# A change to a kernel

A Trainium2 kernel in raw Bass. Each change is traced through the code before it is run; then its result is given, and at the end why.

## The inputs

From the reference program:

~~~python
kernel_name = 'mk_xattn_ffn_d1_seqx_r4_ca4cc9'
~~~

The reference program's inputs, by name, type and shape:

~~~text
x: float32 [2, 512, 256]
ctx_1024: float32 [2, 1024, 256]
L0_xattn_W_Q: float32 [256, 256]
L0_xattn_b_Q: float32 [256]
L0_xattn_W_K: float32 [256, 256]
L0_xattn_b_K: float32 [256]
L0_xattn_W_V: float32 [256, 256]
L0_xattn_b_V: float32 [256]
L0_xattn_W_O: float32 [256, 256]
L0_xattn_b_O: float32 [256]
L0_ffn_router_w: float32 [8, 256]
L0_ffn_router_bias: float32 [8]
L0_ffn_sw1: float32 [256, 512]
L0_ffn_sw3: float32 [256, 512]
L0_ffn_sw2: float32 [512, 256]
L0_ffn_ew1: float32 [8, 256, 256]
L0_ffn_ew2: float32 [8, 256, 256]
~~~

## The kernel

This version passes the check below. Parts that the changes do not touch are left out, as marked.

~~~python
from contextlib import ExitStack
import concourse.bass as bass
from concourse import mybir
F32 = mybir.dt.float32
F32R = mybir.dt.float32r
BF16 = mybir.dt.bfloat16
I32 = mybir.dt.int32
ALU = mybir.AluOpType
ACT = mybir.ActivationFunctionType
AX = mybir.AxisListType
P = 128
B, S, T, D = 2, 512, 1024, 256
NH, DK = 16, 16
NE, HS = 8, 512
HT = HS // P
N = 512
KT = D // P
GH = 4
NG = B * NH // GH
HG = NH // GH
QT = S // P
KP = T // P // 2
UG = GH * KP
NU = NG * UG
H_FIRST = 9
LEAD = 22
TERMS = 3
HP = P // 2
RSTEP = HP // DK
BIAS_ROW = TERMS
ZERO_ROW = BIAS_ROW + 2 * RSTEP
DVE_ENDS = 6
WARM = 16
EPS = 1e-5
PARTS_RING = 6
SLOTS = 3
PR = 8
EARLY = NE
NTL = EARLY + NE + 9
XW = D + 1
XV = 8
NQ = (NTL + 1) // 2
SHARED = EARLY // 2
YR = 6
EW = 8
EXPERT = 2048
LOADS = ((0, 2), (2, 4), (4, EARLY), (8, 10), (10, 12), (12, 18), (18, NTL))
def xattn_ffn(nc, x, ctxT, wqT, wkT, wvT, woP, smalls, bias_rows, sw1, sw3, sw2, ew1, ew2, out):
    splits = [("w", 0), ("c", 0, 0), ("c", 0, 1), ("w", 1), ("w", 2), ("c", 1, 0), ("c", 1, 1)]
    jobs = [("K", 0, 0, 0), ("T", 0, 0, 0), ("T", 0, 1, 0), ("K", 0, 0, 1), ("Q", 0, 0, 0)]
    jobs += [("K", 0, 1, 0), ("K", 0, 1, 1), ("Q", 0, 1, 0)]
    jobs += [("V", 0, i, 0) for i in range(4)] + [("T", 1, 0, 0), ("T", 1, 1, 0)]
    for m in range(2):
        jobs += [("K", 1, m, 0), ("K", 1, m, 1), ("Q", 1, m, 0)]
    jobs += [("V", 1, i, 0) for i in range(4)]
    NJ = len(jobs)
    kq_jobs = [j for j in jobs if j[0] in "KQ"]
    kq_of = {j: c for c, j in enumerate(kq_jobs)}
    def job_frees(i, upto):
        return sum(1 for n in range(upto) if n % 4 == i)
    def around_unit(n):
        todo = []
        if n >= 4:
            q = n // 4 - 1
            if q < NU // 4:
                todo += [("pv", q, n % 4 // 2, n % 2)]
        big, r = n // UG, n % UG
        if r == 11 and big + 1 < NG:
            todo += [("negmax", big + 1)]
        g = big - 1
        if 0 <= g < NG:
            if r == 3:
                todo += [("evac", g)]
            if r == (11 if g < DVE_ENDS else 6) and g < NG - 1:
                todo += [("recip", g)]
            if g == DVE_ENDS and r == 11:
                todo += [("sums", g)]
            if g == DVE_ENDS and r == 12:
                todo += [("norm", g)]
        g = big - 2
        if 0 <= g < DVE_ENDS:
            if r == 5:
                todo += [("sums", g)]
            if r == 9:
                todo += [("norm", g)]
        if n == (HG + 1) * UG + 13:
            todo += [("oproj_part", 0, i // 2, i % 2) for i in range(2 * HG - 2)] + [("oproj", 0)]
        i = n - (NG - 1) * UG - H_FIRST
        if 0 <= i < 8:
            todo += [("h_part", 0, i // KT, i % KT) if i < 4 else ("oproj_part", 1, i // 2 - 2, i % 2)]
        r = n - (NG - 2) * UG
        if 1 <= r <= 4:
            todo += [("stats2", 0, r - 1)]
        if r == 5:
            todo += [("var2", 0)]
        if r == 9:
            todo += [("norm2", 0)]
        if r == 12:
            todo += [("xpose2", 0)]
        if 14 <= r <= 15:
            todo += [("logits", 0, r - 14)]
        if r == 16:
            todo += [("turn_logits", 0)]
        for at, kind in ((18, ("router", 0)), (20, ("choose", 0, 0)), (20, ("choose", 0, 1)), (22, ("rank", 0)),
                         (23, ("place", 0, 0)), (23, ("place", 0, 1)), (29, ("experts", 0)), (30, ("gates", 0))):
            if r == at:
                todo += [kind]
        return todo
    steps = [("stats", 0), ("rstd", 0), ("split", 0), ("split", 1), ("norm1", 0), ("split", 2), ("split", 3)]
    steps += [("job", 0), ("job", 1), ("job", 2), ("mid", 0), ("mid", 1), ("mid", 2), ("job", 3), ("mid", 3)]
    steps += [("job", 4), ("mid", 4), ("split", 4), ("job", 5), ("mid", 5), ("stats", 1), ("rstd", 1)]
    steps += [("job", 6), ("mid", 6), ("job", 7), ("mid", 7), ("norm1", 1), ("job", 8), ("job", 9)]
    steps += [("split", 5), ("split", 6), ("job", 10)]
    beside_max = {0: [11], 2: [12, 13], 4: [14], 6: [15], 8: [16], 10: [17], 12: [18], 13: [19],
                  15: [20], 17: [21], 19: [22], 21: [23]}
    for m in range(LEAD):
        steps.append(("max", m))
        steps += [("job", n) for n in beside_max.get(m, [])]
        if m == 3:
            steps += [("mid", 12), ("mid", 13)]
        if m == UG + 1:
            steps.append(("negmax", 0))
    steps.append(("clear",))
    for n in range(NU + 6):
        if n < NU:
            steps.append(("unit", n, n + LEAD if n + LEAD < NU else None))
        steps += around_unit(n)
    pairs = [(tb, k) for tb in range(2) for k in range(HT)]
    steps += [("oproj_part", 1, 2, 0), ("turn_sums",), ("recip", NG - 1), ("oproj_part", 1, 2, 1), ("sums", NG - 1)]
    steps += [("h", 0), ("norm", NG - 1), ("h_up", 0), ("h_lo", 0), ("h_part", 1, 0, 0), ("h_part", 1, 0, 1)]
    steps += [("h_part", 1, 1, 0), ("oproj", 1), ("h_part", 1, 1, 1), ("h", 1), ("h_part", 2, 0, 0), ("h_part", 2, 0, 1)]
    steps += [("stats2", 1, t) for t in range(4)] + [("var2", 1), ("h_part", 2, 1, 0), ("tx", 0), ("tx_lo", 0)]
    steps += [("h_part", 2, 1, 1), ("h", 2), ("h_up", 1), ("gelu_table",), ("th", 0), ("norm2", 1), ("tx", 1)]
    steps += [("tx_lo", 1), ("tt", 0), ("h_up", 2), ("xpose2", 1), ("th", 1), ("tt_lo", 0), ("tx", 2), ("h_lo", 1)]
    steps += [("exp_table",)] + [("logits", 1, 0), ("logits", 1, 1), ("turn_logits", 1), ("router", 1), ("silu_table",), ("ty", 0)]
    steps += [("tt", 1), ("h_part", 3, 0, 0), ("h_part", 3, 0, 1), ("h_part", 3, 1, 0), ("h_part", 3, 1, 1)]
    steps += [("choose", 1, 0), ("choose", 1, 1), ("tx_lo", 2), ("tt_lo", 1), ("rank", 1), ("h", 3), ("gelu_table",)]
    steps += [("th", 2), ("place", 1, 0), ("place", 1, 1), ("ty", 1), ("h_up", 3), ("tx", 3), ("tx_lo", 3), ("tt", 2)]
    steps += [("tt_lo", 2), ("silu_table",), ("h_mm", 4), ("h", 4), ("gelu_table",), ("h_lo", 2), ("h_lo", 3), ("th", 3)]
    steps += [("ty", 2), ("y", 0, 0), ("h_up", 4), ("y", 0, 1), ("experts", 1), ("tt", 3), ("add_y", 0, 0), ("tt_lo", 3)]
    steps += [("y", 0, 2), ("y", 0, 3), ("silu_table",), ("ty", 3), ("add_y", 0, 1), ("h_lo", 4), ("gates", 1)]
    steps += [("h_mm", 5), ("h", 5), ("h_up", 5), ("h_lo", 5), ("h_mm", 6), ("h", 6), ("tx", 4), ("gelu_table",), ("tx_lo", 4)]
    steps += [("h_up", 6), ("tx", 5), ("th", 4), ("tx_lo", 5), ("h_lo", 6)]
    for q in range(6, NQ + 3):
        for kind, r in (("tx", q), ("th", q - 1), ("tt", q - 2), ("ty", q - 3)):
            if SHARED <= r < NQ:
                steps.append((kind, r))
                if kind in ("tx", "tt"):
                    steps.append((kind + "_lo", r))
        if 0 <= q - NQ + 1 < 4:
            steps.append(("combine", 0, q - NQ + 1))
    steps.append(("silu_table",))
    steps += [("h_mm", 7), ("h", 7), ("h_up", 7), ("h_lo", 7)]
    steps += [("y_part", k) for k in range(HT)] + [("add_y", 1, 0), ("add_y", 1, 1)]
    steps += [("combine", 1, t) for t in range(4)]
    def tiles_of(q):
        return range(2 * q, min(2 * q + 2, NTL))
    def width(q):
        return D * len(tiles_of(q))
    ring_at = {}
    for st in steps:
        if st[0] == "unit" and st[2] is not None:
            ring_at[("max", st[2])] = len(ring_at)
        if st[0] in ("max", "xpose2", "rank") or st == ("negmax", 0) or st[0] == "h_mm":
# ... lines 165 to 176 left out
    for st in steps:
# ... lines 178 to 182 left out
    ALL_TILES = len(tile_at)
    def tiles_upto(n):
        return tile_at[("score", n, 1)] + 1
    NSW = 6
    NCH = NSW + 2 * NE
# ... lines 188 to 191 left out
    def chunk_src(c):
        if c < NSW:
            return sw_src[c]
        q = (c - NSW) // 2 % NE
        return (ew1, ew2)[(c - NSW) % 2][q].rearrange("(k p) n -> p k n", p=P)
    with ExitStack() as ctx:
        def sb(name, shape, dt):
            return ctx.enter_context(nc.sbuf_tensor(name, shape, dt))
        def sem(name):
            return ctx.enter_context(nc.semaphore(name))
        psum = ctx.enter_context(nc.psum_tensor("psum", [P, 8, N], F32))
        bank = [psum[:, i, :] for i in range(8)]
        acc = bank[3]
        x_sb = sb("x_sb", [P, 8, D], F32)
        EWT = sb("EWT", [P, 2 * NE, 1024], F32R)
        R1 = EWT[:, 0:8, :]
        SWH = sb("SWH", [P, NSW, 1024], F32R)
        WH = sb("WH", [P, 10, N], F32R)
        XT = sb("XT", [P, 8, N], F32R)
        PB = sb("PB", [P, PR, 2 * N], F32)
        VA = sb("VA", [P, B, 8, NH, DK + 1], F32)
        S2 = sb("S2", [P, 4, 1024], F32R)
        slots = [(t[:, i:i + 2, :], t[:, i + 2:i + 4, :]) for t, i in ((EWT, 12), (S2, 0), (EWT, 8))]
        QS = [q.rearrange("p a b -> p (a b)").rearrange("p (j t) -> p j t", j=GH) for q, _ in slots]
        KS = [k.rearrange("p a b -> p (a b)").rearrange("p (j t) -> p j t", j=GH) for _, k in slots]
        RAW = sb("RAW", [P, 2, N], F32)
        TMP = sb("TMP", [P, 3, N], F32)
        RU = sb("RU", [P, N], F32R)
# ... lines 220 to 226 left out
        ident = sb("ident", [P, P], F32)
        identb = sb("identb", [P, P], BF16)
        identr = sb("identr", [P, P], F32R)
        selr = sb("selr", [P, P], F32R)
        sel = sb("sel", [P, P], F32)
# ... lines 232 to 258 left out
        WK, WQ, WV = 0, 1, 2
# ... lines 260 to 262 left out
        U = [TMP[:, 0, :], TMP[:, 1, :]]
        RC = TMP[:, 2, :]
# ... lines 265 to 275 left out
        def rows_of(lo, hi):
            return xgp[:, lo - XV:hi - XV] if XV <= lo < XV + 10 else xgv[:, lo % (XV + 10):(hi - 1) % (XV + 10) + 1]
# ... lines 278 to 281 left out
        yk = PB[:, 0:4, 0:N].rearrange("p t (k n) -> p t k n", k=2)
        work = [xnf[:, 4 * (1 - b) * XW:4 * (2 - b) * XW] for b in range(B)]
        lower = sb("lower", [P, P], BF16)
        ones = identb
        before = sb("before", [P, NE, NE], F32)
        steps128 = sb("steps128", [P, 4], F32)
        rows128 = sb("rows128", [P, NE + 1], F32)
        spare = sb("spare", [P, NTL], F32)
        ids = sb("ids", [P, 2 * B, 4], F32)
        column = sel
        kept = va[0][:, XV * XW:]
        gk = kept[:, 0:16].rearrange("p (b k t) -> p b k t", b=B, k=2)
        pos = kept[:, 16:32].bitcast(I32).rearrange("p (b i) -> p b i", b=B)
        texp = kept[:, 32:49].bitcast(I32)
        sidx = kept[:, 49:49 + NTL].bitcast(I32)
        left, left_row = kept[:, 74:82], kept[:, 82:90]
        both_b = kept[:, 92:108].bitcast(BF16).rearrange("p (t e) -> p t e", e=NE)
        rt = [w[:, 0:10 * 4 * NE].rearrange("p (i t e) -> p i t e", i=10, e=NE) for w in work]
        qs_d = [nc.dram_tensor(f"qs_d{m}", (B, 2, 2, DK, GH, N) if m == 0 else (B, 2, DK, 2, GH, N), F32,
                               kind="Internal").ap() for m in range(2)]
        xs_d = nc.dram_tensor("xs_d", (NTL * P, XW), F32, kind="Internal").ap()
        ys_d = nc.dram_tensor("ys_d", (NTL * P + 2 * B * S, D), F32, kind="Internal").ap()
        ks_d = [nc.dram_tensor(f"ks_d{m}", (B, 2, 2, 2, DK, GH, N) if m == 0 else (B, 2, 2, DK, 2, GH, N), F32,
                               kind="Internal").ap() for m in range(2)]
        ld_x = [sem(f"ld_x{b}") for b in range(B)]
        ld_ctx = [sem(f"ld_ctx{i}") for i in range(3)]
        ld_w = [sem(f"ld_w{w}") for w in range(3)]
        ld_wo = sem("ld_wo")
        ld_small = sem("ld_small")
        ld_rows = sem("ld_rows")
        consts = sem("consts")
        const_step = sem("const_step")
        one_row = sem("one_row")
        one_sum = sem("one_sum")
        ks_init = sem("ks_init")
        qs_init = sem("qs_init")
        acc_zero = sem("acc_zero")
        var_ready = sem("var_ready")
        rstd_guess = sem("rstd_guess")
        dve_chain = sem("dve_chain")
        xn_ready = sem("xn_ready")
        split_hi = sem("split_hi")
        w_lo = sem("w_lo")
        ctx_lo = [sem(f"ctx_lo{b}") for b in range(B)]
        pool_split = sem("pool_split")
        rw_split = sem("rw_split")
        pool_chain = sem("pool_chain")
        jobs_done = sem("jobs_done")
        job_free = [sem(f"job_free{i}") for i in range(4)]
        xt_hi = sem("xt_hi")
        kq_hi = sem("kq_hi")
        kq_full = sem("kq_full")
        kq_lo = sem("kq_lo")
        kq_stored = [sem(f"kq_stored{c}") for c in range(len(kq_jobs))]
        stk_loaded = [sem(f"stk_loaded{i}") for i in range(SLOTS)]
        bias_loaded = [sem(f"bias_loaded{i}") for i in range(2)]
        ring_full = sem("ring_full")
        ring_empty = [sem(f"ring_empty{i}") for i in range(2)]
        negm_ready = sem("negm_ready")
        scores_done = sem("scores_done")
        exp_done = sem("exp_done")
        pv_done = sem("pv_done")
        u_ready = sem("u_ready")
        a_hi = sem("a_hi")
        a_lo = sem("a_lo")
        bo_added = sem("bo_added")
        wraw_loaded = [sem(f"wraw_loaded{i}") for i in range(2)]
        w_split = sem("w_split")
        t2_hi = sem("t2_hi")
        rt_logits = sem("rt_logits")
        logits_done = sem("logits_done")
        logits_copied = sem("logits_copied")
        su_loaded = sem("su_loaded")
        su_recip = sem("su_recip")
        su_split = sem("su_split")
# ... lines 357 to 368 left out
        order_consts = sem("order_consts")
# ... lines 370 to 396 left out
        def ring_bank(st, i=0):
            return bank[4 + 2 * (ring_at[st] % 2) + i]
        def slot_empty(st):
            return ring_empty[ring_at[st] % 2]
        def freed(st):
            return ring_empty[ring_at[st] % 2], ring_at[st] // 2 + 1
        def h_bank(p, i):
            return bank[2 + i] if p == 1 else ring_bank(("h", p), i)
        def stack_count(g):
            return 16 * (3 * TERMS * (g // SLOTS + 1) + 2 * (g // SLOTS) + (2 if g % SLOTS else TERMS))
        def store_count(c):
            return 16 * (2 if kq_jobs[c][:3] == ("K", 1, 0) else 1)
        def ys_count(q):
            return 16 * sum(len(tiles_of(r)) for r in range(q + 1) if r % YR == q % YR)
        def kq_bias(kind, m):
            return bqk[:, m:m + 1] if kind == "Q" else bqk[:, 2 + m:3 + m]
        def wait_first_bias(eng):
            eng.wait_ge(*freed(("negmax", 0)))
            eng.wait_ge(stk_loaded[1], stack_count(1))
            eng.wait_ge(stk_loaded[2], 32)
        def bias_row(eng, g, r):
            c, row = r // 2, r % 2 * HP + BIAS_ROW + RSTEP * (r // 2)
            eng.dma_start(raw(QS[g % SLOTS][row:row + 1, :, :]), nrow[GH * c:GH * c + GH, :]).then_inc(bias_loaded[g % 2], 16)
        @block.sync
        def _(sp):
# ... lines 422 to 431 left out
            def wait_parts(c):
                n = jobs.index(kq_jobs[c])
                sp.wait_ge(job_free[n % 4], n // 4 + 1)
                if c >= PARTS_RING:
                    sp.wait_ge(kq_lo, c - PARTS_RING + 1)
# ... lines 437 to 450 left out
            def fill_first_stack(c):
                kind, b, m, tb = kq_jobs[c]
                if c == 0:
                    sp.wait_ge(ks_init, 1)
                    sp.wait_ge(qs_init, 1)
                wait_parts(c)
                src = raw(parts[c])
                for half in ((tb,) if kind == "K" else range(2)):
                    for r, term in enumerate((0, 0, 1) if kind == "K" else (0, 1, 0)):
                        dst = (KS if kind == "K" else QS)[0][half * HP + r:(half + 1) * HP:RSTEP, :, :]
                        sp.dma_start(raw(dst), src[0:HP, term, :]).then_inc(stk_loaded[0], 16)
            def copy_const_rows(s):
                for stk in (KS, QS):
                    sp.dma_start(raw(stk[s][BIAS_ROW::RSTEP, :, :]), raw(stk[0][BIAS_ROW::RSTEP, :, :]))\
                        .then_inc(stk_loaded[s], 16)
# ... lines 466 to 486 left out
            def load_bias(g):
                if g:
                    sp.wait_ge(exp_done, tile_at[("negmax", g)] + 1)
                else:
                    wait_first_bias(sp)
                for r in range(4) if g else range(2):
                    bias_row(sp, g, r)
            def load_chunk(c):
                if c == 0:
                    for done in range(len(kq_jobs) - PARTS_RING, len(kq_jobs)):
                        sp.wait_ge(kq_stored[done], store_count(done))
                if c >= 2:
                    sp.wait_ge(w_split, c - 1)
                dst = RAW[:, c % 2, :]
                if c >= 4:
                    dst = dst.rearrange("p (k n) -> p k n", k=2)
                sp.dma_start(dst, chunk_src(c)).then_inc(wraw_loaded[c % 2], 16)
# ... lines 504 to 516 left out
            def sums_out(g):
                sp.wait_ge(u_ready, g + 1)
                if g:
                    sp.wait_ge(su_recip, g)
                sp.dma_start(sums16[:, :], U[g % 2][DK::32, :]).then_inc(su_loaded, 16)
            def sums_in(g):
                sp.wait_ge(su_split, g + 1)
                if g:
                    done = ("sums", g - 1)
                    sp.wait_ge(*((scores_done, tile_at[done] + 1) if done in tile_at else (ring_full, ring_at[done] + 1)))
                for i in range(2):
                    sp.dma_start(raw(RU[DK + i::32, :]), raw(rsum_hl[:, i, :])).then_inc(ru_loaded, 16)
            def copy_x(b):
                sp.wait_ge(xn_ready, 12 + 4 * b)
                sp.wait_ge(pv_done, 4 * HG * KP * (b + 1))
                dst = xq[b].rearrange("p (t c) -> p t c", c=XW)
                sp.dma_start(dst[:, :, 0:D], xn[:, 4 * b:4 * b + 4, :]).then_inc(x_copied[b], 16)
            def fill_xs():
                sp.wait_ge(blank_ready, 1)
                src = blank.rearrange("p (o c) -> p o c", o=1).broadcast_to([P, NTL, XW])
                sp.dma_start(xs_d.rearrange("(n p) c -> p n c", p=P), src).then_inc(xs_filled, 16)
            def load_xs(i):
                lo, hi = LOADS[i]
                if lo == 0:
                    sp.wait_ge(xs_filled, 16)
                    sp.wait_ge(x_sorted[0], 16 * 2 * 4)
                if lo == EARLY:
                    sp.wait_ge(x_sorted[1], 16 * 2 * 4)
                if lo == XV + 10:
                    sp.wait_ge(x_lo, SHARED)
                sp.dma_start(rows_of(lo, hi), xs_d[lo * P:hi * P, :].rearrange("(n p) c -> p n c", p=P))\
                    .then_inc(xs_loaded[i], 16)
# ... lines 549 to 587 left out
        def _(pool):
            pool.memset(exp_in[:, :], 0.0).then_inc(exp_zero, 1)
            pool.memset(mhalf[:, :], -0.5).then_inc(const_step, 1)
            for t in (ident, identb, sel):
                pool.memset(t[:, :], 0.0).then_inc(const_step, 1)
            pool.memset(one_rows[:, :], 0.0).then_inc(const_step, 1)
            pool.wait_ge(const_step, 5)
            for k in range(4):
                pool.affine_select(out=one_rows[:, k:k + 1], in_=one_rows[:, k:k + 1], compare_op=ALU.not_equal,
                                   fill=1.0, base=-(HP * (k // 2) + BIAS_ROW + RSTEP * (k % 2)), pattern=[[0, 1]],
                                   channel_multiplier=1).then_inc(one_row, 1)
            for t in (ident, identb):
                pool.affine_select(out=t[:, :], in_=t[:, :], compare_op=ALU.not_equal, fill=1.0, base=0,
                                   pattern=[[-1, P]], channel_multiplier=1).then_inc(consts, 1)
            sv = sel[:, :].rearrange("p (a i) -> p a i", a=4)
            pool.affine_select(out=sv, in_=sv, compare_op=ALU.not_equal, fill=1.0, base=-DK,
                               pattern=[[-32, 4], [0, 32]], channel_multiplier=1).then_inc(const_step, 1)
            pool.wait_ge(const_step, 6)
            pool.affine_select(out=sv, in_=sv, compare_op=ALU.not_equal, fill=1.0, base=-DK - 1,
                               pattern=[[-32, 4], [0, 32]], channel_multiplier=1).then_inc(consts, 1)
            pool.memset(raw(RU[:, :]), 0.0).then_inc(ru_zero, 1)
            pool.wait_ge(consts, 3)
            pool.tensor_scalar(identr[:, :], ident[:, :], 1.0, 1.0, ALU.mult, ALU.mult).then_inc(consts_r, 1)
            pool.tensor_scalar(selr[:, :], sel[:, :], 1.0, 1.0, ALU.mult, ALU.mult).then_inc(consts_r, 1)
            pool.memset(VA[:, :, :, :, DK:DK + 1], 1.0).then_inc(consts, 1)
            for e in range(NE):
                pool.memset(desc[:, e:e + 1], float(NE - e)).then_inc(consts, 1)
            def guess_rstd(n, ts):
                pool.wait_ge(var_ready, n)
                pool.tensor_tensor(rstd0[:, ts], ve[:, ts], mhalf[:, :], ALU.pow).then_inc(rstd_guess, 1)
            for st in steps:
                if st[0] == "rstd":
                    guess_rstd(1 + st[1], slice(4 * st[1], 4 * st[1] + 4))
                elif st[0] == "job" and jobs[st[1]][0] in "KQ" and kq_of[jobs[st[1]]] >= PARTS_RING:
                    n, c = st[1], kq_of[jobs[st[1]]]
                    pool.wait_ge(kq_full, c - PARTS_RING + 1)
                    pool.wait_ge(job_free[n % 4], n // 4 + 1)
                    pool.tensor_tensor(parts[c % PARTS_RING][:, 1, :], kq_sum[c % 2],
                                       raw(parts[c % PARTS_RING][:, 0, :]), ALU.subtract).then_inc(kq_lo, 1)
# ... lines 627 to 634 left out
            def negated_maxima(g):
                hi, lo = nhl[:, g % 2, :, 0, :], nhl[:, g % 2, :, 1, :]
                nv = negm[:, g % 2].rearrange("p j q -> p q j")
                pool.wait_ge(*freed(("max", UG * g + UG - 1)))
                if g == 2:
                    pool.wait_ge(ring_full, ring_at[("negmax", 0)] + 1)
                elif g > 2:
                    pool.wait_ge(scores_done, tile_at[("negmax", g - 2)] + 1)
                pool.tensor_scalar(hi, nv, 1.0, 1.0, ALU.mult, ALU.mult).then_inc(pool_chain, 1)
                splits_done[0] += 1
                pool.wait_ge(pool_chain, splits_done[0])
                pool.tensor_tensor(lo, nv, raw(hi), ALU.subtract).then_inc(negm_ready, 1)
# ... lines 647 to 660 left out
            def split_chunk(c):
# ... lines 662 to 664 left out
                else:
                    s = c - NSW
                    hi, lo = EWT[:, s, 0:N], EWT[:, s, N:]
                    if c == NSW:
                        pool.wait_ge(jobs_done, NJ)
                    if s == EW:
                        pool.wait_ge(scores_done, tiles_upto(UG * (NG - 2) - 1))
# ... lines 672 to 677 left out
            def split_reciprocals(g):
                pool.wait_ge(su_recip, g + 1)
                if g:
                    pool.wait_ge(ru_loaded, 32 * g)
                pool.tensor_scalar(rsum_hl[:, 0], rsum16[:, :], 1.0, 1.0, ALU.mult, ALU.mult).then_inc(pool_chain, 1)
                splits_done[0] += 1
                pool.wait_ge(pool_chain, splits_done[0])
                pool.tensor_tensor(rsum_hl[:, 1], rsum16[:, :], raw(rsum_hl[:, 0]), ALU.subtract)\
                    .then_inc(su_split, 1)
            def write_ids(dst, b, k):
                pool.tensor_copy(dst.rearrange("p (t c) -> p t c", c=XW)[:, :, D], ids[:, 2 * b + k]).then_inc(ids_ready, 1)
# ... lines 689 to 702 left out
            pool.tensor_copy(ids[:, :, :], ids_i).then_inc(order_consts, 1)
            pool.affine_select(out=lower[:, :], in_=lower[:, :], compare_op=ALU.is_gt, fill=0.0, base=0,
                               pattern=[[1, P]], channel_multiplier=-1).then_inc(order_consts, 1)
            pool.affine_select(out=before[:, :, :], in_=before[:, :, :], compare_op=ALU.is_gt, fill=0.0, base=0,
                               pattern=[[1, NE], [-1, NE]], channel_multiplier=0).then_inc(order_consts, 1)
            pool.wait_ge(order_consts, 13)
# ... lines 709 to 736 left out
            def sort_x(b):
                pool.wait_ge(pos_ready, b + 1)
                pool.wait_ge(xs_filled, 16)
                pool.wait_ge(ids_ready, 2 * b + 2)
                for k, rows_k in enumerate((xnf[:, 4 * b * XW:4 * (b + 1) * XW], xq[b])):
                    if k:
                        pool.wait_ge(x_copied[b], 16)
                    for t in range(4):
                        at = pos[:, b, 4 * k + t:4 * k + t + 1]
                        pool.indirect_dma_start(xs_d, bass.IndirectOffsetOnAxis(at, 0),
                                                rows_k[:, t * XW:(t + 1) * XW], None).then_inc(x_sorted[b], 16)
            def scatter_y(q):
                pool.wait_ge(y_out, q + 1)
                for j, i in enumerate(tiles_of(q)):
                    pool.indirect_dma_start(ys_d, bass.IndirectOffsetOnAxis(sidx[:, i:i + 1], 0),
                                            ys[q % YR][:, j * D:(j + 1) * D], None).then_inc(ys_stored[q % YR], 16)
# ... lines 753 to 762 left out
        def _(act):
            def split_high(i):
                it = splits[i]
                if it[0] == "w":
                    act.wait_ge(ld_w[it[1]], 16)
                    act.activation(w_hl[it[1]][0], wraw[:, it[1]], ACT.Copy).then_inc(split_hi, 1)
                else:
                    act.wait_ge(ld_ctx[it[2] if it[1] == 0 else 2], 16)
                    c = 2 * it[1] + it[2]
                    act.activation(R1[:, c, :], PB[:, c, :], ACT.Copy).then_inc(split_hi, 1)
            def job(n):
                kind, b, m, tb = jobs[n]
                if kind == "T":
                    act.wait_ge(jobs_done, n + 1)
                    act.activation(xt_hl[0][:, m, b, :], bank[n % 4][:, :], ACT.Copy).then_inc(xt_hi, 1)
                if kind == "V":
                    act.wait_ge(jobs_done, n + 1)
                    act.activation(VA[:, b, 2 * m:2 * m + 2, :, 0:DK],
                                   bank[n % 4].rearrange("p (t h d) -> p t h d", t=2, h=NH), ACT.Copy)\
                       .then_inc(job_free[n % 4], 1)
                if kind in "KQ":
                    c = kq_of[jobs[n]]
                    act.wait_ge(jobs_done, n + 1)
                    if c == 0:
                        act.wait_ge(ld_small, 16)
                    if c >= PARTS_RING:
                        act.wait_ge(kq_stored[c - PARTS_RING], store_count(c - PARTS_RING))
                        if c == PARTS_RING:
                            act.wait_ge(stk_loaded[0], stack_count(0))
                        if c >= PARTS_RING + 2:
                            act.wait_ge(kq_lo, c - PARTS_RING - 1)
                        act.activation(kq_sum[c % 2], bank[n % 4][:, :], ACT.Identity,
                                       bias=kq_bias(kind, m)).then_inc(kq_full, 1)
                        act.activation(parts[c % PARTS_RING][:, 0, :], bank[n % 4][:, :], ACT.Identity,
                                       bias=kq_bias(kind, m)).then_inc(job_free[n % 4], 1)
                    else:
                        act.activation(parts[c][:, 0, :], bank[n % 4][:, :], ACT.Identity,
                                       bias=kq_bias(kind, m)).then_inc(kq_hi, 1)
# ... lines 801 to 814 left out
            def hidden(p):
                tb, k = pairs[p]
                if p == 1:
                    act.wait_ge(h_full, 1)
                else:
                    act.wait_ge(ring_full, ring_at[("h", p)] + 1)
                if p == 0:
                    act.wait_ge(pv_done, 4 * (NU // 4 - 1))
                e = HT * tb + k
                if e >= 4:
                    act.wait_ge(ht_ready, e - 3)
                act.activation(PB[:, e % 4, N:], h_bank(p, 0), ACT.Silu).then_inc(g_ready, 1)
# ... lines 827 to 850 left out
            def load_table(kind):
                i = next(warmed)
                act.activation(table_out[:, i:i + 1], exp_in[:, :], tables[kind])
# ... lines 854 to 858 left out
            for st in steps:
# ... lines 860 to 865 left out
                elif st[0] == "evac" and st[1] < DVE_ENDS:
# ... lines 867 to 870 left out
                    elif g == 0:
                        act.wait_ge(acc_zero, 1)
                        act.wait_ge(kq_lo, len(kq_jobs) - PARTS_RING)
                    act.activation(U[g % 2], acc, ACT.Copy).then_inc(u_ready, 1)
                elif st[0] == "norm" and st[1] < DVE_ENDS:
                    g = st[1]
                    act.wait_ge(rc_ready, g + 1)
                    if g == 0:
                        act.wait_ge(jobs_done, NJ)
                    if g == HG:
                        act.wait_ge(ring_full, ring_at[("oproj", 0)] + 1)
# ... lines 882 to 918 left out
        def _(dve):
            chain = [0]
            def link(ins):
                chain[0] += 1
                ins.then_inc(dve_chain, 1)
                dve.wait_ge(dve_chain, chain[0])
            def variances(b):
                ts = slice(4 * b, 4 * b + 4)
                for t in range(4 * b, 4 * b + 4):
                    last = dve.bn_aggr(mv[:, t, :], stats[:, t, :])
                link(last)
                dve.tensor_scalar(ve[:, ts], mv[:, ts, 1], EPS, None, ALU.add).then_inc(var_ready, 1)
            def refine_rstd(n, ts):
                dve.wait_ge(rstd_guess, n)
                link(dve.tensor_tensor(nt1[:, ts], rstd0[:, ts], rstd0[:, ts], ALU.mult))
                link(dve.tensor_tensor(nt2[:, ts], nt1[:, ts], ve[:, ts], ALU.mult))
                link(dve.tensor_scalar(nt1[:, ts], nt2[:, ts], -0.5, 1.5, ALU.mult, ALU.add))
                link(dve.tensor_tensor(rstd[:, ts], rstd0[:, ts], nt1[:, ts], ALU.mult))
            def normalise(t):
                dve.tensor_scalar(xn[:, t, :], x_sb[:, t, :], mv[:, t, 0:1], rstd[:, t:t + 1],
                                  ALU.subtract, ALU.mult).then_inc(xn_ready, 1)
            def split_low(i):
                it = splits[i]
                if it[0] == "w":
                    dve.wait_ge(split_hi, i + 1)
                    dve.tensor_tensor(w_hl[it[1]][1], wraw[:, it[1]], raw(w_hl[it[1]][0]), ALU.subtract)\
                        .then_inc(w_lo, 1)
                else:
                    c = it[2]
                    dve.wait_ge(split_hi, i + 1)
                    dve.tensor_tensor(R1[:, 4 + c, :], PB[:, c, :], raw(R1[:, c, :]), ALU.subtract)\
                       .then_inc(ctx_lo[0], 1)
            def job(n):
                kind, b, m, tb = jobs[n]
                if kind == "T":
                    i = 2 * b + m
                    dve.wait_ge(xt_hi, i + 1)
                    dve.tensor_tensor(xt_hl[1][:, m, b, :], bank[n % 4][:, :], raw(xt_hl[0][:, m, b, :]),
                                      ALU.subtract).then_inc(job_free[n % 4], 1)
                if kind in "KQ" and kq_of[jobs[n]] < PARTS_RING:
                    c = kq_of[jobs[n]]
                    dve.wait_ge(kq_hi, c + 1)
                    hi, lo = parts[c][:, 0, :], parts[c][:, 1, :]
                    dve.scalar_tensor_tensor(out=lo, in0=bank[n % 4][:, :], scalar=kq_bias(kind, m), in1=raw(hi),
                                             op0=ALU.add, op1=ALU.subtract).then_inc(job_free[n % 4], 1)
            bc = lambda v: v.broadcast_to([P, 4, NE])
            def per_token(b, i):
                return rs[:, i, 4 * b:4 * b + 4].rearrange("p (t o) -> p t o", o=1)
# ... lines 967 to 989 left out
                def first_max(oh):
                    link(dve.tensor_reduce(per_token(b, 0), sel_, AX.X, ALU.max))
                    link(dve.tensor_tensor(eq, sel_, bc(per_token(b, 0)), ALU.is_equal))
                    link(dve.tensor_tensor(w_, eq, bc(dsv), ALU.mult))
                    link(dve.tensor_reduce(per_token(b, 1), w_, AX.X, ALU.max))
                    link(dve.tensor_tensor(oh, w_, bc(per_token(b, 1)), ALU.is_equal))
# ... lines 996 to 1020 left out
            def chosen(b):
                return work[b][:, 6 * 4 * NE:8 * 4 * NE].rearrange("p (k n) -> p k n", k=2)
            def twice(v):
                return v.rearrange("p (o n) -> p o n", o=1).broadcast_to([P, 2, v.shape[1]])
# ... lines 1025 to 1057 left out
            def cube(b, lo, a, n):
                return work[b][:, lo:lo + a * n].rearrange("p (a n) -> p a n", n=n)
            def spots(b):
                w = work[b]
                return [w[:, 320 + NE * i:328 + NE * i] for i in range(3)]
            def totals(b):
                ring_wait(("rank", b))
                rk = work[b][:, 344:384]
                dve.tensor_copy(rk, ring_bank(("rank", b))[:, 0:40]).then_inc(slot_empty(("rank", b)), 1)
                dve.wait_ge(*freed(("rank", b)))
                return rk[:, 32:40], rk[:, 0:32].rearrange("p (t e) -> p t e", e=NE)
            def tiles_in(b, count, op):
                tiles, first, ends = spots(b)
                link(dve.tensor_tensor(cube(b, 384, NE, 4), last1(count, 4), mid1(steps128[:, :], NE), op))
                link(dve.tensor_reduce(tiles, cube(b, 384, NE, 4), AX.X, ALU.add))
                link(dve.tensor_tensor(cube(b, 416, NE, NE), before[:, :, :], mid1(tiles, NE), ALU.mult))
                link(dve.tensor_reduce(first, cube(b, 416, NE, NE), AX.X, ALU.add))
            def positions(b):
                link(dve.tensor_tensor(cube(b, 0, 2, 4 * NE), chosen(b), twice(work[b][:, 480:512]), ALU.mult))
                link(dve.tensor_reduce(tiles_f(b), cube(b, 0, 8, NE), AX.X, ALU.add))
                dve.tensor_copy(pos[:, b, :], tiles_f(b)).then_inc(pos_ready, 1)
# ... lines 1079 to 1141 left out
            def tiles_f(b):
                return work[b][:, 96:104]
            def combine(b, t):
                dve.wait_ge(yk_loaded[t], 16 * (b + 1))
                dst = x_sb[:, 4 * b + t, :]
                for k in range(2):
                    last = dve.scalar_tensor_tensor(out=dst, in0=yk[:, t, k], scalar=gk[:, b, k, t:t + 1], in1=dst,
                                                    op0=ALU.mult, op1=ALU.add)
                    if k == 0:
                        link(last)
                last.then_inc(combined, 1)
            def group(kind, q):
                w = width(q)
                if kind == "tx_lo":
                    dve.wait_ge(x_hi, q + 1)
                    i, last = tiles_of(q)[0], tiles_of(q)[-1] + 1
                    dve.tensor_tensor(sidx[:, i:last], rows_of(i, last)[:, :, D], spare[:, i:last], ALU.max)
                    hi, lo = xb[q % 2]
                    dve.tensor_tensor(lo[:, 0:w], bank[0][:, 0:w], raw(hi[:, 0:w]), ALU.subtract).then_inc(x_lo, 1)
                else:
                    dve.wait_ge(h_hi, q + 1)
                    hi, lo = hb[q % 2]
                    dve.tensor_tensor(lo[:, 0:w], bank[2][:, 0:w], raw(hi[:, 0:w]), ALU.subtract).then_inc(h_lo, 1)
            def ring_wait(st):
                dve.wait_ge(ring_full, ring_at[st] + 1)
            def maxima(m):
                g, r = m // UG, m % UG
                if r == 0 and g >= 2:
                    dve.wait_ge(negm_ready, g - 1)
                ring_wait(("max", m))
                k0 = 4 + 2 * (ring_at[("max", m)] % 2)
                dve.tensor_reduce(negm[:, g % 2, r // QT, r % QT:r % QT + 1],
                                  psum[:, k0:k0 + 2, :].rearrange("p a n -> p (a n)"), AX.X, ALU.max, negate=True)\
                   .then_inc(slot_empty(("max", m)), 1)
            def xt_low(i, b, src):
                dve.wait_ge(t2_hi, 2 * b + i + 1)
                return dve.tensor_tensor(xt_hl[1][:, i, b, :], src, raw(xt_hl[0][:, i, b, :]), ALU.subtract)
            dve.memset(raw(QS[0][:, :, :]), 0.0).then_inc(qs_init, 1)
            dve.wait_ge(one_row, 4)
            dve.tensor_reduce(one_col[:, :], one_rows[:, :], AX.X, ALU.add).then_inc(one_sum, 1)
            for st in steps:
                if st[0] == "mid":
                    job(st[1])
                elif st[0] == "clear":
                    dve.wait_ge(job_free[3], job_frees(3, NJ))
                    dve.memset(acc, 0.0).then_inc(acc_zero, 1)
                elif st[0] == "split" and splits[st[1]][:2] != ("c", 1):
                    split_low(st[1])
                elif st[0] == "stats":
                    dve.wait_ge(ld_x[st[1]], 16)
                    for t in range(4 * st[1], 4 * st[1] + 4):
                        last = dve.bn_stats(stats[:, t, :], x_sb[:, t, :])
                    link(last)
                    variances(st[1])
                elif st[0] == "norm1":
                    refine_rstd(1 + st[1], slice(4 * st[1], 4 * st[1] + 4))
                    for t in range(4 * st[1], 4 * st[1] + 4):
                        normalise(t)
                elif st[0] == "stats2":
                    b, t = st[1:]
                    dve.wait_ge(*freed(("oproj", b)))
                    link(dve.bn_stats(stats[:, 4 * b + t, :], x_sb[:, 4 * b + t, :]))
                elif st[0] == "var2":
                    variances(st[1])
                elif st[0] == "norm2":
                    b = st[1]
                    if b == 1:
                        dve.wait_ge(bias_loaded[(NG - 1) % 2], 64 * (NG // 2))
                    refine_rstd(3 + b, slice(4 * b, 4 * b + 4))
                    for t in range(4 * b, 4 * b + 4):
                        normalise(t)
                elif st[0] == "evac" and st[1] >= DVE_ENDS:
                    g = st[1]
                    dve.wait_ge(pv_done, 4 * (g + 1) * KP)
                    dve.wait_ge(rc_ready, g - 1)
                    dve.tensor_copy(U[g % 2], acc).then_inc(u_ready, 1)
                elif st[0] == "norm" and st[1] >= DVE_ENDS:
                    g = st[1]
                    dve.wait_ge(*(freed(("sums", g)) if g < NG - 1 else (sums_read, 1)))
                    bias = bv_sb[:, g % HG:g % HG + 1]
                    dve.tensor_scalar(ao[g % HG][0], RC, bias, None, ALU.add).then_inc(a_hi, 1)
                    dve.wait_ge(a_hi, g + 1)
# ... lines 1224 to 1296 left out
        def _(pe):
            def product(dst, a_hl, b_hl, first=True, last=True):
                for i, (u, v) in enumerate(((0, 0), (0, 1), (1, 0))):
                    r = pe.matmul(dst, a_hl[u], b_hl[v], start=first and i == 0, stop=last and i == 2)
                return r
            def job(n):
                kind, b, m, tb = jobs[n]
                o = bank[n % 4]
                if n >= 4:
                    pe.wait_ge(job_free[n % 4], n // 4)
                if kind == "T":
                    pe.wait_ge(xn_ready, 4 * b + 4)
                    pe.wait_ge(consts, 2)
                    for t in range(4):
                        r = pe.transpose(o[:, t * P:(t + 1) * P], xn[:, 4 * b + t, m * P:(m + 1) * P], ident[:, :])
                elif kind == "K":
                    pe.wait_ge(w_lo, 1)
                    pe.wait_ge(ctx_lo[b], tb + 1)
                    for kt in range(KT):
                        r = product(o[:, :], [w[:, kt, m * P:(m + 1) * P] for w in w_hl[WK]],
                                    [c[2 * b + tb][:, kt, :] for c in ctx_hl], kt == 0, kt == KT - 1)
                elif kind == "Q":
                    pe.wait_ge(w_lo, 2)
                    for kt in range(KT):
                        t = jobs.index(("T", b, kt, 0))
                        pe.wait_ge(job_free[t % 4], t // 4 + 1)
                    for kt in range(KT):
                        r = product(o[:, :], [w[:, kt, m * P:(m + 1) * P] for w in w_hl[WQ]],
                                    [t[:, kt, b, :] for t in xt_hl], kt == 0, kt == KT - 1)
                else:
                    pe.wait_ge(w_lo, 3)
                    pe.wait_ge(ctx_lo[b], 1 if m < 2 else 2)
                    for t in range(2):
                        c0 = (2 * m + t) % 4 * P
                        for kt in range(KT):
                            r = product(o[:, t * D:(t + 1) * D], [c[2 * b + m // 2][:, kt, c0:c0 + P] for c in ctx_hl],
                                        [w[:, kt, :] for w in w_hl[WV]], kt == 0, kt == KT - 1)
                r.then_inc(jobs_done, 1)
            def hidden_part(p, i, kt):
                tb, k = pairs[p]
                w, c0 = SWH[:, 2 * i + kt, :], k * P
                return product(h_bank(p, i), [w[:, u * N + c0:u * N + c0 + P] for u in range(2)],
                               [v[:, kt, tb, :] for v in xt_hl], kt == 0, kt == KT - 1)
            def ring_wait(st):
                if ring_at[st] >= 2:
                    pe.wait_ge(slot_empty(st), ring_at[st] // 2)
            def tile_wait(t):
                if t < 3:
                    pe.wait_ge(job_free[t], job_frees(t, NJ))
                else:
                    pe.wait_ge(exp_done, t - 2)
            def score(n, i):
                g, r = n // UG, n % UG
                kp, j, s = r // GH, r % GH, g % SLOTS
                t = tile_at[("score", n, i)]
                tile_wait(t)
                rows = slice(i * HP, (i + 1) * HP)
                pe.matmul(bank[t % 3], KS[s][rows, j, kp * P:(kp + 1) * P], QS[s][rows, j, :],
                          start=True, stop=True).then_inc(scores_done, 1)
            def maxima(m, half):
                g, r = m // UG, m % UG
                s, j, qt = g % SLOTS, r // QT, r % QT
                rows = slice(half * HP, (half + 1) * HP)
                return pe.matmul(ring_bank(("max", m), half), QS[s][rows, j, qt * P:(qt + 1) * P],
                                 KS[s][rows, j, :], start=True, stop=True)
            def stack_wait(g):
                pe.wait_ge(stk_loaded[g % SLOTS], stack_count(g))
            expert_at = {}
            def weights(i, w, kt):
                if EARLY <= i < EARLY + NE:
                    at = (i - EARLY) * EXPERT + w * 2 * N + kt * D
                    return [EWf[:, at + u * N:at + u * N + D] for u in range(2)]
                at = expert_at[i] + w * 2 * N + kt * D
                return [EWf[:, bass.ds(at + u * N, D)] for u in range(2)]
            def load_experts(q):
                ts = tiles_of(q)
                if EARLY <= ts[0] < EARLY + NE:
                    return
                lo = ts[0] if ts[0] < EARLY else ts[0] - NE
                expert_at.update(zip(ts, nc.values_load_multi_w_load_instructions(
                    texp[0:1, lo:lo + len(ts)], engines=[mybir.EngineType.PE], min_val=0, max_val=EXPERT * (NE - 1),
                    skip_runtime_bounds_check_because="a count of at most NE - 1 times EXPERT")[1]))
# ... lines 1379 to 1431 left out
            for _ in range(WARM):
                pe.matmul(bank[3], identb[:, :], RU[:, :].bitcast(BF16)[:, 0:N], start=True, stop=True)
            for st in steps:
                if st[0] == "job":
# ... lines 1436 to 1458 left out
                elif st[0] == "negmax":
# ... lines 1460 to 1468 left out
                    for qt in range(QT):
                        last = pe.matmul(o[0:2 * GH, qt * P:(qt + 1) * P],
                                         nhl[:, g % 2, qt].rearrange("p c j -> p (c j)"), identr[:, :],
                                         start=True, stop=True)
                    last.then_inc(turned, 1)
                elif st[0] == "pv":
                    q, kk, ch = st[1:]
                    cols = slice(ch * N // 2, (ch + 1) * N // 2)
                    g, kp = q // KP, q % KP
                    if kk == 0 and ch == 0:
                        pe.wait_ge(exp_done, tiles_upto(4 * q + 3))
                        if kp == 0:
                            if g:
                                pe.wait_ge(u_ready, g)
                            else:
                                pe.wait_ge(acc_zero, 1)
                    b, hg = g // HG, g % HG
                    for j in range(GH):
                        last = pe.matmul(acc[32 * j:32 * j + DK + 1, cols], VA[:, b, kp + KP * kk, GH * hg + j, :],
                                         PB[:, (4 * q + j) % PR, kk * N:(kk + 1) * N][:, cols],
                                         start=(kp == kk == ch == 0), stop=(kp == KP - 1 and kk == ch == 1))
                    last.then_inc(pv_done, 1)
                elif st[0] == "sums":
                    g = st[1]
                    if g == NG - 1:
                        pe.wait_ge(su_recip, NG)
                        for t in range(4):
                            r = pe.transpose(bank[1][:, t * P:(t + 1) * P], RC[:, t * P:(t + 1) * P], ident[:, :])
                        r.then_inc(sums_spread, 1)
                        continue
                    if st in tile_at:
                        tile_wait(tile_at[st])
                        o, filled = bank[tile_at[st] % 3], scores_done
                    else:
                        ring_wait(st)
                        o, filled = ring_bank(st), ring_full
                    pe.wait_ge(ru_loaded, 32 * (g + 1))
                    pe.matmul(o[:, :], selr[:, :], RU[:, :], start=True, stop=True).then_inc(filled, 1)
                elif st[0] == "turn_sums":
                    pe.wait_ge(exp_done, ALL_TILES)
                    pe.wait_ge(u_ready, NG)
                    for t in range(4):
                        r = pe.transpose(bank[0][:, t * P:(t + 1) * P], U[(NG - 1) % 2][:, t * P:(t + 1) * P], ident[:, :])
                    r.then_inc(sums_turned, 1)
                elif st[0] in ("oproj_part", "oproj"):
                    b, hg, banks = (*st[1:3], (st[3],)) if st[0] == "oproj_part" else (st[1], HG - 1, range(2))
                    if st[2:] == (0, 0):
                        pe.wait_ge(pool_split, 1)
                        ring_wait(("oproj", b))
                    pe.wait_ge(a_lo, HG * b + hg + 1)
                    for i in banks:
                        o = ring_bank(("oproj", b), i)
                        for t in range(2):
                            t0 = (2 * i + t) * P
                            last = product(o[:, t * D:(t + 1) * D], [a[:, t0:t0 + P] for a in ao[hg]],
                                           [w[:, hg, :] for w in wo_hl], t == 0 and hg == 0, t == 1 and hg == HG - 1)
                    if st[0] == "oproj":
                        last.then_inc(ring_full, 1)
                elif st[0] == "xpose2":
                    b = st[1]
                    pe.wait_ge(xn_ready, 8 + 4 * b + 4)
                    ring_wait(st)
                    for i in range(2):
                        for t in range(4):
                            r = pe.transpose(ring_bank(st, i)[:, t * P:(t + 1) * P],
                                             xn[:, 4 * b + t, i * P:(i + 1) * P], ident[:, :])
                    r.then_inc(ring_full, 1)
                elif st[0] == "logits":
                    b, kt = st[1:]
                    if kt == 0:
                        pe.wait_ge(rw_split, 1)
                        pe.wait_ge(*freed(("xpose2", b)))
                        ring_wait(("router", b))
                    r = product(ring_bank(("router", b), 1)[0:NE, :], [rw[:, u, kt, :] for u in range(2)],
                                [v[:, kt, b, :] for v in xt_hl], kt == 0, kt == KT - 1)
                    if kt == KT - 1:
# ... lines 1545 to 1599 left out
                elif st[0] == "rank":
# ... lines 1601 to 1605 left out
                    for t in range(4):
                        pe.matmul(o[:, t * NE:(t + 1) * NE], lower[:, :], both_b[:, t, :], start=True, stop=t == 0)
                        for i in range(t):
                            pe.matmul(o[:, t * NE:(t + 1) * NE], ones[:, :], both_b[:, i, :], start=False, stop=i == t - 1)
# ... lines 1610 to 1614 left out
def raw(ap):
    return ap.bitcast(F32)
_OUTS = [((1024, 256), 'float32')]
def kernel(**inputs):
# ... lines 1619 to 1624 left out
    def by_d(v):
        w = v.reshape(-1, 2, 2, GH, DK)
        halves = w[:, 0].transpose(0, 1, 3, 2), w[:, 1].transpose(0, 3, 1, 2)
        return _np.concatenate([h.reshape(-1, P) for h in halves], axis=1).reshape(v.shape)
    def by_partition(v):
        return v.reshape(KT, P, -1).transpose(1, 0, 2).reshape(P, -1)
    def padded(v):
        rows = v.reshape(HG, GH, DK, -1).transpose(1, 2, 0, 3)
        out = _np.zeros((GH, 32, HG, v.shape[-1]), v.dtype)
        out[:, :DK] = rows
        return out.reshape(P, HG, -1)
# ... lines 1636 to 1650 left out
    for name, v in data.items():
        v = _np.ascontiguousarray(v)
        arrays[f"in_{name}_dram"] = v
        args.append(nc.dram_tensor(f"in_{name}_dram", v.shape, _mybir.dt.from_np(v.dtype), kind="ExternalInput").ap())
    args.append(nc.dram_tensor("out_0_dram", (B * S, D), F32, kind="ExternalOutput").ap())
# ... lines 1656 to 1659 left out
~~~

## The check

Each version is built for the chip and then run in the instruction-level simulator with its race detector on. The run must end, and the outputs must be finite and agree with the reference within bounds. A version can fail by a data race, a semaphore race, a deadlock, NaN or inf, wrong values, a read of memory that it has not written, or a refusal by the build. The simulator fills memory that was never written with NaN and refuses most reads of bytes that still belong to an earlier tile.

## Change 1, to the kernel above

~~~diff
--- before.py
+++ after.py
@@ -31,6 +31,7 @@
 ZERO_ROW = BIAS_ROW + 2 * RSTEP
 DVE_ENDS = 6
 WARM = 16
+FILLS = 4
 EPS = 1e-5
 PARTS_RING = 6
 SLOTS = 3
@@ -120,10 +121,14 @@
             steps += [("mid", 12), ("mid", 13)]
         if m == UG + 1:
             steps.append(("negmax", 0))
-    steps.append(("clear",))
+    steps.append(("fill", 0))
     for n in range(NU + 6):
         if n < NU:
             steps.append(("unit", n, n + LEAD if n + LEAD < NU else None))
+        if n < FILLS - 1:
+            steps.append(("fill", n + 1))
+        if n == FILLS - 2:
+            steps.append(("clear",))
         steps += around_unit(n)
     pairs = [(tb, k) for tb in range(2) for k in range(HT)]
     steps += [("oproj_part", 1, 2, 0), ("turn_sums",), ("recip", NG - 1), ("oproj_part", 1, 2, 1), ("sums", NG - 1)]
@@ -316,6 +321,7 @@
         ks_init = sem("ks_init")
         qs_init = sem("qs_init")
         acc_zero = sem("acc_zero")
+        filled_up = sem("filled_up")
         var_ready = sem("var_ready")
         rstd_guess = sem("rstd_guess")
         dve_chain = sem("dve_chain")
@@ -1183,7 +1189,7 @@
                 if st[0] == "mid":
                     job(st[1])
                 elif st[0] == "clear":
-                    dve.wait_ge(job_free[3], job_frees(3, NJ))
+                    dve.wait_ge(filled_up, FILLS)
                     dve.memset(acc, 0.0).then_inc(acc_zero, 1)
                 elif st[0] == "split" and splits[st[1]][:2] != ("c", 1):
                     split_low(st[1])
@@ -1504,6 +1510,12 @@
                         o, filled = ring_bank(st), ring_full
                     pe.wait_ge(ru_loaded, 32 * (g + 1))
                     pe.matmul(o[:, :], selr[:, :], RU[:, :], start=True, stop=True).then_inc(filled, 1)
+                elif st[0] == "fill":
+                    if st[1] == 0:
+                        pe.wait_ge(job_free[3], job_frees(3, NJ))
+                    for _ in range(2):
+                        r = pe.matmul(acc, identr[:, :], RU[:, :], start=True, stop=True)
+                    r.then_inc(filled_up, 1)
                 elif st[0] == "turn_sums":
                     pe.wait_ge(exp_done, ALL_TILES)
                     pe.wait_ge(u_ready, NG)
~~~

### Trace

1. The diff, hunk by hunk.
   - `FILLS = 4`: a constant.
   - Steps: `("fill", 0)` takes the place of `("clear",)` before unit 0. Fills 1, 2 and 3 follow units 0, 1 and 2, and `("clear",)` follows fill 3.
   - `filled_up`: one new semaphore.
   - DVE `clear`: its wait changes from `job_free[3]` to `filled_up >= FILLS`; the memset of `acc` (bank 3) is unchanged.
   - PE `fill`: fill 0 waits on `job_free[3]`. Each fill issues two matmuls `identr` x `RU` into `acc`; the second increments `filled_up`.

2. Step list by hand.
   - n=0: unit 0, then `0 < 3` gives fill 1.
   - n=1: unit 1, then fill 2.
   - n=2: unit 2, fill 3, and `n == 2` gives clear.
   - n=3: `3 < 3` is false.
   - With fill 0 that makes four fills, each with one increment, so `filled_up` ends at 4. The DVE waits for 4, the full total, and PE alone increments. No partial count or second producer can meet that wait.
   - Do the new tuples shift ring or tile numbering? The printed `ring_at` conditions name `unit`, `max`, `xpose2`, `rank`, `negmax` and `h_mm`, none of them `fill`. The rest of those loops is left out and not guessed at. The relative order of units and maxima is unchanged.

3. Bank 3 before the first fill.
   - Jobs use `bank[n % 4]`. `jobs` has 5+3+4+2+6+4 = 24 entries, so bank 3 holds jobs 3, 7, 11, 15, 19 and 23, and `job_frees(3, NJ)` is 6.
   - All 24 jobs are issued by `("max", 21)`, before fill 0.
   - Could a reader on ACT or DVE still be in bank 3 when fill 0 writes? `job_free[3]` is raised by the last reader of each job: the ACT copy for V, the DVE subtraction for early K/Q, and the second ACT activation for late K/Q. All six are required, so every read has ended.
   - Score tiles use `bank[t % 3]` (banks 0 to 2) and the rings use banks 4 to 7. No unit between the fills touches bank 3. No collision is found here.

4. Removed DVE wait.
   - `job_free[3]` used to order the memset after ACT's last read of bank 3. Is that order lost?
   - The chain is now: ACT or DVE read, `job_free[3] >= 6`, PE fill 0, fills 1 to 3, `filled_up >= 4`, DVE memset. The increment sits on the second matmul itself. The Trainium skill states that matmuls start and complete in program order, and that an engine-attached increment fires on completion, so the fourth increment covers all eight matmuls.
   - The memset is therefore ordered after both old readers and new writers.

5. Memset against the PV products.
   - The first pv is at n=4 (`n >= 4`, q=0, kk=0, ch=0). It has `pe.wait_ge(acc_zero, 1)` when `kp == 0` and g is 0. The memset precedes `acc_zero`, so bank 3 is not shared there.
   - The fills leave the has_written bits set. Does that make PV add onto something stale? For kp=kk=ch=0, each j has `start=True` on `acc[32*j:32*j+17, 0:256]`. The skill says such a matmul clears the bits of the whole 2 KiB bank on the quadrants written, here quadrant j. Columns 256 to 511 then come with ch=1 and start false on clear bits, so they overwrite.
   - Rows 32j+17 to 32j+31 are not written by PV. They keep the memset's zeros, since the memset comes after the last fill. `evac` therefore reads zeros there as before.

6. Operands of the fill.
   - `acc` is `[128, 512]` F32, exactly one bank. `identr` is `[P, P]` F32R and `RU` is `[P, 512]` F32R. The contraction is 128, the output has 128 rows, and `sums` already pairs an F32R square with `RU`. The form is legal.
   - Who wrote `identr` before fill 0? Pool, with `consts_r`. A PE wait for it is not printed. However, the `negmax` 0 step, placed after max 17, already uses `identr` as an operand on PE, earlier in the same queue. Whatever orders that read covers the later fill too. The deciding lines 1460 to 1468 are left out.
   - `RU` is zeroed by Pool with `ru_zero`. The `WARM` matmuls read its bytes on PE before all the steps, so the same ordering covers the fill. Their wait lies in omitted lines.
   - The product is zero and finite, and it is overwritten in any case.

7. The later writer of `RU`.
   - `sums_in(0)` DMAs into rows `RU[DK + i::32, :]`. For g=0 it waits only for `su_split >= 1`, with no wait on a PE read. Could it overwrite `RU` under fill 3?
   - `su_split` follows `su_recip`. `sums_out(0)` waits for `u_ready >= 1` and feeds `su_loaded`; the reciprocal lines are omitted, but they must take the sums from there.
   - `u_ready` 1 comes from ACT `evac` 0, whose branch has `act.wait_ge(acc_zero, 1)`. `acc_zero` follows `filled_up >= 4`. The chain thus runs back past every fill read, and the new reads close before the DMA.

8. Cycle check.
   - Fill 0 waits for job 23's ACT copy, which needs `jobs_done` 24 from already issued PE work. The first score tiles waited on `job_free[0..2]` in the same manner.
   - PE then runs units 0 to 2 with maxima 22 to 24. Each needs a ring slot from earlier DVE maxima, and DVE performs those before `clear` in its own order.
   - Tiles 4 and 5 of unit 2, at two tiles a unit, wait for `exp_done` 2 and 3. The ACT exponentials of units 0 and 1 are partly left out. The printed waits on `acc_zero` are only `evac` 0 and pv 0, both later.
   - DVE waits at `clear` for fill 3, and PE reaches fill 3 without needing anything after `clear`. PE then waits at n=4 for `acc_zero`, which DVE supplies. No cycle is found.

9. Other neighbours.
   - DVE maxima 22 to 24 now run before the memset. They touch `negm` and banks 4 to 7, and each has its own `ring_wait`. Their `ring_full` comes from PE after fill 0, so nothing they use needed the moved wait.
   - The new locals `r` and `_` in the PE branch collide with nothing. SBUF and PSUM sizes do not grow. One more semaphore is small beside the 256 on the core, of which some are reserved.

10. Weighing. The riskiest access is the read of `RU` by the late fills against the unguarded `sums_in(0)` DMA; `act.wait_ge(acc_zero, 1)` together with `dve.wait_ge(filled_up, FILLS)` closes it. The next risk is bank 3 between fills and memset, closed by the full count of 4. What remains is only the omitted waits for `identr` and `RU`, which earlier PE reads already require. The forecast is that the version passes.

Verdict before the run: it passes the check (chance of passing: 91 in 100).

### Result

The version passed the check. It also gave the right result on a Trainium2 chip.

## Why change 1 passed

A near version failed with a data race:

~~~text
RaceCondition: Single-core race (core 0)
READ(identb) without proper synchronization with prior op WRITE(identb) which is Pool instruction #60, but this READ is only synchronized with Pool instructions through #45.
Prior Instruction I-500 :  PL Memset wait:S[jobs_done]>=1 out=[dt.bfloat16@identb_set:[[128, 128], [1, 128]]] mode=Const constant=16256  update:S[order_consts]++1
Current Instruction I-3064 :  PE Matmult wait:S[job_free3]>=6 out=[dt.float32@psum_set+1536:[[4096, 128], [1, 512]]] in=[dt.bfloat16@RU_set:[[1024, 128], [1, 512]], dt.bfloat16@identb_set:[[128, 128], [1, 128]]] start_tensor_calc=True stop_tensor_calc=True tile_size=(128, 128) tile_position=(0, 0) 
~~~

From that version to this one:

~~~diff
--- before.py
+++ after.py
@@ -1515,5 +1515,5 @@
                         pe.wait_ge(job_free[3], job_frees(3, NJ))
                     for _ in range(2):
-                        r = pe.matmul(acc, identb[:, :], RU[:, :].bitcast(BF16)[:, 0:N], start=True, stop=True)
+                        r = pe.matmul(acc, identr[:, :], RU[:, :], start=True, stop=True)
                     r.then_inc(filled_up, 1)
                 elif st[0] == "turn_sums":
~~~

The easiest place to break was the choice of operands for the added matmuls. In this version they read `identr[:, :]` and `RU[:, :]`. `identr` has one printed writer, the Pool `tensor_scalar` that increments `consts_r`. The `negmax` step 0 puts matmuls with `identr` on the same PE queue before fill 0, so any wait those need also covers the fill. That wait itself is not printed.

The near version read `identb[:, :]` instead. `identb` starts as an identity, which the `WARM` matmuls read, but `ones = identb` gives the same buffer a second life. The message names Pool memset I-500 (constant 16256, bf16 1.0), which waits only for `jobs_done` >= 1 and increments `order_consts`. Fill matmul I-3064 waits for `job_free3` >= 6, and PE is synchronized with Pool only through #45, while the memset is #60. So the read and the rewrite are unordered. The deciding rule, from the message, is that a read needs a synchronized path from the prior write. The product is overwritten by `dve.memset(acc, 0.0)`, but that does not order the read.

Bank 3 itself is ordered by `job_free[3]` before fill 0 and by `dve.wait_ge(filled_up, FILLS)` after fill 3.

The trace in hindsight. The forecast was right. Step 6 decided it: `identr` is read by `negmax` 0 earlier on the PE queue; it rested on left-out lines for the wait itself and for `RU`. Step 8 also rested on left-out lines.
With `t - 2`, tiles 4 and 5 wait for `exp_done` 2 and 3 as step 8 says; that they are the tiles of unit 2 rests on the omitted numbering, and nothing printed contradicts it.
The pass settles, for the simulator, the doubts about `identr`, `RU` and a cycle; the chip run gave the right result separately. The trace did not consider the second life of `identb`, which this version does not read in the fills.

To carry over. When added matmuls borrow a constant as a dummy operand, list every writer of that buffer, including those under an alias such as `ones = identb`, and check that the read is ordered against each of them, either after that write or before it, even if the product is thrown away.
